# A change to a kernel

A Trainium2 kernel in raw Bass. Each change is traced through the code before it is run; then its result is given, and at the end why.

## The inputs

From the reference program:

~~~python
kernel_name = 'mk_flamingo_gated_d1_seqx_r8_348f5e'
~~~

The reference program's inputs, by name, type and shape:

~~~text
x: float32 [8, 128, 256]
ctx_2048: float32 [8, 128, 256]
g_xattn: float32 [1]
g_ffn: float32 [1]
L0_xattn_ssm_kernel: float32 [16, 256]
L0_xattn_D: float32 [16]
L0_ffn_router_w: float32 [256, 8]
L0_ffn_router_b: float32 [8]
L0_ffn_expert_w: float32 [8, 256, 256]
L0_ffn_expert_b: float32 [8, 256]
L0_ffn_out_w: float32 [256, 256]
L0_ffn_out_b: float32 [256]
~~~

## The kernel

This version passes the check below. Parts that the changes do not touch are left out, as marked.

~~~python
from contextlib import ExitStack
import concourse.bass as bass
from concourse import mybir
F32 = mybir.dt.float32
F32R = mybir.dt.float32r
U32 = mybir.dt.uint32
ALU = mybir.AluOpType
ACT = mybir.ActivationFunctionType
P = 128
HD = 8
HB = HD // 2
EPS = 1e-5
RING = 4
SLOTS = 8
RAW = 4
LOADS = 4
TOEP = ((0, 1), (1, 3), (4, 4), (8, 4), (12, 4))
BY_VECTOR = (0, 8, 13, 15, 18, 23, 24, 28, 30)
HALVED_BY_DVE, HALVED_BY_POOL = (1, 2, 3, 4, 5), (6, 7)
WARM_UP = (12, 1, 6, 1, 5, 5)
SUMS = (16, 18, 19, 21)
HALVES = (15, 15, 17)
ZTS = (27, 29, 30, 31)
ROUTER_SPLIT = 27
X_SCALES, X1_SCALES = 13, 27
ROUTER_REL = 15
WREL = (16, 18, 24, 29)
LATE_SUMS = (1, 2, 3, 4)
LATE_SPLIT = 5
LATE_ZTS = (10, 10, 12, 12)
LATE_ROUTE = 13
MIXED = (13, 15, 19, 21, 23, 25, 29)
PROJECTED = 5
def flamingo_kernel(nc, x, ctx_in, g_xattn, g_ffn, ssm_kernel, ssm_d, router_w, router_b, expert_w, expert_b,
                    out_w, out_b, out):
    B, S, L = x.shape
    H = ssm_kernel.shape[0]
    E = expert_w.shape[0]
    C = L // P
    G = 2
    BG = B // G
    CB = C * BG
    NP = HD * HD - HB * HB
    NPU = HB * HD
    BL = B // LOADS
    EP = E // 2
    assert S == P and H * HD == P and L == C * P and C == 2 and E * 4 * L * 4 <= 16 * 2048
    with ExitStack() as stack:
        def sb(name, shape, dt=F32):
            return stack.enter_context(nc.sbuf_tensor(name, shape, dt))
        def sem(name):
            return stack.enter_context(nc.semaphore(name))
# ... lines 53 to 71 left out
        obias = sb("obias", [P, L])
# ... lines 73 to 79 left out
        tgains = sb("tgains", [P, 2])
        halfg = sb("halfg", [P, 2])
# ... lines 82 to 85 left out
        sumsq = sb("sumsq", [P, 2 * B])
        vareps = sb("vareps", [P, 2 * B])
        rstd = sb("rstd", [P, 2 * B])
        shift = sb("shift", [P, 2 * B])
        qscale = sb("qscale", [P, B])
        junk = sb("junk", [P, 2 * L])
        lg = sb("lg", [P, BG * E])
        top = sb("top", [P, BG * 8])
        topi = sb("topi", [P, BG * 8], U32)
        topf = sb("topf", [P, BG * 2])
        gap = sb("gap", [P, BG])
        tgap = sb("tgap", [P, BG])
        gate2 = sb("gate2", [P, 2 * BG])
        eids = sb("eids", [P, E])
        hit = sb("hit", [P, 2 * BG * E])
        gates_t = sb("gates_t", [P, B * E])
        scratch = nc.dram_tensor("kpad_dram", [H, L + P], F32, kind="Internal").ap()
        xv = x_t[:, :].rearrange("p (b l) -> p b l", b=B)
        cv = ctx_t[:, :].rearrange("p (b l) -> p b l", b=B)
        qv = q_t[:, :].rearrange("p (b l) -> p b l", b=B)
        ctxT = ctxT_t[:, :].rearrange("p (g c b n) -> p g c b n", g=G, c=C, b=BG)
# ... lines 107 to 122 left out
        ow_hi = ow_hi_t[:, :].rearrange("p (c n) -> p c n", c=C)
        ow_lo = ow_lo_t[:, :].rearrange("p (c n) -> p c n", c=C)
        ow = ow_t[:, :].rearrange("p (c n) -> p c n", c=C)
        last_mixT = zq_t[:, 0:C * P]
        lgT_sb = qT_t[0:E, 0:BG * P]
        rw = rw_t[:, :].rearrange("p (c n) -> p c n", c=C)
        lgv = lg[:, :].rearrange("p (b e) -> p b e", b=BG)
        topv = top[:, :].rearrange("p (b e) -> p b e", b=BG)
        topiv = topi[:, :].rearrange("p (b e) -> p b e", b=BG)
        topfv = topf[:, :].rearrange("p (b k) -> p b k", b=BG)
        hitv = hit[:, :].rearrange("p (k b e) -> p k b e", k=2, b=BG)
        gates = gates_t[:, :].rearrange("p (b e) -> p b e", b=B)
        mvv = mv[:, :].rearrange("p (b k) -> p b k", k=2)
        ring = [stack.enter_context(nc.psum_tensor(f"ring{i}", [P, 512], F32)) for i in range(RING)]
        red = [stack.enter_context(nc.psum_tensor(f"red{i}", [P, 512], F32)) for i in range(2)]
        zbank = stack.enter_context(nc.psum_tensor("zbank", [P, 512], F32))
        obank = stack.enter_context(nc.psum_tensor("obank", [P, 512], F32))
        zbanks = (zbank, red[1])
        taps_in = sem("taps_in")
        scratch_written = sem("scratch_written")
        gains_in = sem("gains_in")
        context_in = [sem(f"context_in{i}") for i in range(LOADS)]
        x_in = [sem(f"x_in{i}") for i in range(LOADS)]
        toeplitz_in = [sem(f"toeplitz_in{i}") for i in range(len(TOEP))]
        router_in = sem("router_in")
# ... lines 148 to 152 left out
        out_bias_in = sem("out_bias_in")
# ... lines 154 to 174 left out
        logit_rows_ready = sem("logit_rows_ready")
        experts_ready = sem("experts_ready")
        mixture_transposed = sem("mixture_transposed")
        projected = sem("projected")
        tanh_ready = sem("tanh_ready")
# ... lines 180 to 183 left out
        late_queries_ready = sem("late_queries_ready")
        z_ready = sem("z_ready")
        z_high_ready = sem("z_high_ready")
        weights_high_ready = sem("weights_high_ready")
        out_weights_high_ready = sem("out_weights_high_ready")
        logits_evacuated = sem("logits_evacuated")
        logit_rows_evacuated = sem("logit_rows_evacuated")
        gap_tanh_ready = sem("gap_tanh_ready")
        gelu_ready = sem("gelu_ready")
        mixture_high_ready = sem("mixture_high_ready")
        taps_reversed = sem("taps_reversed")
        dve_products_ready = sem("dve_products_ready")
        dve_halved = sem("dve_halved")
        row_stats_ready = sem("row_stats_ready")
        moments_ready = sem("moments_ready")
        first_variances_ready = sem("first_variances_ready")
        first_query_scales_ready = sem("first_query_scales_ready")
        first_queries_ready = sem("first_queries_ready")
        dve_queries_evacuated = sem("dve_queries_evacuated")
        read_out = sem("read_out")
        x1_ready = sem("x1_ready")
        z_low_ready = sem("z_low_ready")
        router_split_ready = sem("router_split_ready")
        gain_terms_ready = sem("gain_terms_ready")
        tops_ready = sem("tops_ready")
        gap_ready = sem("gap_ready")
        indices_ready = sem("indices_ready")
        gate_pair_ready = sem("gate_pair_ready")
        hits_ready = sem("hits_ready")
        gates_ready = sem("gates_ready")
        mixed_in = sem("mixed_in")
        out_weights_low_ready = sem("out_weights_low_ready")
# ... lines 216 to 218 left out
        BLOCKS = [(b, k) for k in range(EP) for b in range(BG)] + [(b, k) for b in range(BG, B) for k in range(EP)]
        def due(schedule, n):
            return [i for i, at in enumerate(schedule) if at == n]
        def added(b, k):
            return 2 * BLOCKS.index((b, k)) + 2
        def rows(src, b0, n):
            return src[b0:b0 + n].rearrange("b s l -> s b l")
        def load(eng, dst, src, done, i):
            eng.dma_start(dst[:, BL * i:BL * (i + 1), :], rows(src, BL * i, BL)).then_inc(done[i], 16)
        def everywhere(src, offset, n):
            return bass.AP(src.tensor, offset, [[0, P], [1, n]])
        def backwards(tensor, width, offset):
            return bass.AP(tensor, offset + P - 1, [[width, P], [P, C], [-1, P]])
        def raw_weights(sp, e):
            if e >= RAW:
                sp.wait_ge(weights_high_ready, e - RAW + 1)
                sp.wait_ge(weights_low_ready, e - RAW + 1)
            sp.dma_start(raw[:, e % RAW], expert_w[e].rearrange("(c p) n -> p c n", c=C)).then_inc(weights_in[e], 16)
        def raw_bias(sp, e):
            sp.wait_ge(weights_in[e], 16)
            sp.dma_start(raw[P - 1:P, e % RAW, 1, :], expert_b[e:e + 1, :]).then_inc(bias_in[e], 16)
        @block.sync
        def _(sp):
# ... lines 242 to 257 left out
            sp.dma_start(rwlast[:, :], everywhere(router_w, (L - 1) * E, E)).then_inc(router_in, 16)
            sp.dma_start(obias[:, :], everywhere(out_b, 0, L)).then_inc(out_bias_in, 16)
            sp.dma_start(ow, out_w.rearrange("(c p) n -> p c n", c=C)).then_inc(out_weights_in, 16)
            sp.wait_ge(router_in, 32)
# ... lines 262 to 276 left out
        def by_vector(n):
            return n in BY_VECTOR
        def products(eng, n, done):
# ... lines 280 to 291 left out
            eng.tensor_tensor(dst[:, :, NPU:NP].rearrange("p a (i j) -> p a i j", i=HB),
                              upper.unsqueeze(3).to_broadcast([P, CB, HB, HB]),
                              upper.unsqueeze(2).to_broadcast([P, CB, HB, HB]), ALU.mult).then_inc(done, 1)
        def halve_sum(eng, b, done):
            eng.wait_ge(read_out, (b // BG + 1) * H)
            terms = zq[:, b // BG, :, :, :].rearrange("p (c b) i n -> p c b (i n)", c=C)[:, :, b % BG, :]
            eng.tensor_tensor(terms[:, :, 0:HB * P], terms[:, :, 0:HB * P], terms[:, :, HB * P:HD * P],
                              ALU.add).then_inc(done, 1)
        @block.gpsimd
        def _(pool):
            def inverse_std(n):
                pool.tensor_tensor(rstd[:, BG * n:BG * (n + 1)], vareps[:, BG * n:BG * (n + 1)], neghalf[:, :],
                                   ALU.pow).then_inc(inverse_std_ready, 1)
            def scales(n):
                own = slice(BG * n, BG * (n + 1))
                pool.wait_ge(squares_ready, BG * n)
                pool.tensor_scalar(vareps[:, own], sumsq[:, own], 1.0 / L, EPS, ALU.mult,
                                   ALU.add).then_inc(variances_ready, 1)
                pool.wait_ge(variances_ready, n)
                inverse_std(n)
                pool.wait_ge(inverse_std_ready, n + 1)
                scale = rstd[:, own]
                if n == 1:
                    pool.wait_ge(tanh_ready, 1)
                    scale = qscale[:, own]
                    pool.tensor_scalar(scale, rstd[:, own], tgains[:, 0:1], None,
                                       ALU.mult).then_inc(late_query_scales_ready, 1)
                    pool.wait_ge(late_query_scales_ready, 1)
                pool.tensor_tensor(shift[:, own], negmean[:, own], scale, ALU.mult).then_inc(shifts_ready, 1)
            def relative(e):
                if e == 0:
                    pool.wait_ge(last_rows_in, 16)
                pool.wait_ge(bias_in[e], 16)
                r = e % RAW
                pool.tensor_tensor(raw[:, r, 0, :], raw[:, r, 0, :], wlast[:, e, :], ALU.subtract)
                pool.tensor_tensor(raw[0:P - 1, r, 1, :], raw[0:P - 1, r, 1, :], wlast[0:P - 1, e, :],
                                   ALU.subtract).then_inc(weights_relative, 1)
            def weights_low(e):
                pool.wait_ge(weights_high_ready, e + 1)
                pool.tensor_tensor(w_lo[:, :, e, :], raw[:, e % RAW], w_hi[:, :, e, :].bitcast(F32),
                                   ALU.subtract).then_inc(weights_low_ready, 1)
            pool.memset(kpad[:, L:L + P], 0.0).then_inc(constants_ready, 1)
            pool.memset(ident[:, :], 0.0).then_inc(zeroed, 1)
# ... lines 335 to 341 left out
            for n in range(2 * H):
# ... lines 343 to 349 left out
                if n == ROUTER_REL:
                    pool.wait_ge(router_bias_in, 16)
                    pool.tensor_tensor(rw[:, 0], rw[:, 0], rwlast[:, :], ALU.subtract)
                    pool.tensor_tensor(rw[0:P - 1, 1], rw[0:P - 1, 1], rwlast[0:P - 1, :],
                                       ALU.subtract).then_inc(router_relative, 1)
                for i in due(WREL, n):
                    relative(i)
# ... lines 357 to 371 left out
                relative(e)
            scales(3)
            for e in range(first + 2, E):
                weights_low(e)
            for b in range(B):
                if b == 0:
                    pool.wait_ge(gain_terms_ready, 3)
                pool.wait_ge(z_ready, b + 1)
                pool.tensor_tensor(xv[:, b, :], xv[:, b, :], obias[:, :], ALU.add).then_inc(bias_added, 1)
        @block.scalar
        def _(act):
            act.preload_act_table(ACT.Gelu_apprx_tanh)
            for i in range(2):
# ... lines 385 to 389 left out
            def evacuate(dst, banks, ready, done, i):
                act.wait_ge(ready, i + 1)
                g, k = divmod(i, BG // BL)
                act.activation(dst[:, g, :, BL * k:BL * (k + 1), :].rearrange("p c b n -> p c (b n)"),
                               banks[i % 2][:, :].rearrange("p (c n) -> p c n", c=C), ACT.Copy).then_inc(done, 1)
            def statistics(n):
                b, calls = n % B, n - BG
                if n >= B:
                    act.wait_ge(x1_ready, b + 1)
                elif b % BL == 0:
                    act.wait_ge(x_in[b // BL], 16)
                act.activation(junk[:, 0:L], xv[:, b, :], ACT.Identity, scale=-1.0 / L,
                               accum_out=negmean[:, n:n + 1]).then_inc(means_ready, 1)
                act.wait_ge(means_ready, calls + 1)
                if calls:
                    act.wait_ge(squares_ready, calls)
                act.activation(junk[:, L:2 * L], xv[:, b, :], ACT.Square, bias=negmean[:, n:n + 1],
                               accum_out=sumsq[:, n:n + 1]).then_inc(squares_ready, 1)
            def queries(i):
                act.wait_ge(shifts_ready, 1)
                for b in range(BL * i, BL * (i + 1)):
                    act.activation(backwards(q_t, B * L, b * L), xv[:, b, :].rearrange("p (c n) -> p c n", c=C),
                                   ACT.Identity, scale=qscale[:, b:b + 1],
                                   bias=shift[:, b:b + 1]).then_inc(late_queries_ready, 1)
            def split_weights(e):
                act.wait_ge(weights_relative, e + 1)
                act.activation(w_hi[:, :, e, :], raw[:, e % RAW], ACT.Copy).then_inc(weights_high_ready, 1)
            def projection_high():
                act.wait_ge(out_weights_in, 16)
                act.activation(ow_hi_t[:, :], ow_t[:, :], ACT.Copy).then_inc(out_weights_high_ready, 1)
            def normalise(b):
                if b % BG == 0:
                    act.wait_ge(shifts_ready, 2 + b // BG)
                    act.wait_ge(ones_ready, 1)
                act.activation(qv[:, b, 0:L - 1], xv[:, b, 0:L - 1], ACT.Identity, scale=rstd[:, B + b:B + b + 1],
                               bias=shift[:, B + b:B + b + 1]).then_inc(z_ready, 1)
            def z_high(b):
                act.wait_ge(zT_ready, b + 1)
                act.activation(zT_hi[:, b].rearrange("p c n -> p (c n)"), zbanks[b % 2][:, 0:L],
                               ACT.Copy).then_inc(z_high_ready, 1)
            def route(g):
                act.wait_ge(logits_ready, g + 1)
                act.activation(lgT_sb[:, :], red[0][0:E, :], ACT.Copy).then_inc(logits_evacuated, 1)
            def route_columns(g):
                act.wait_ge(logit_rows_ready, g + 1)
                if g:
                    act.wait_ge(gates_ready, g)
                act.activation(lg[:, :], red[1][:, 0:BG * E], ACT.Copy).then_inc(logit_rows_evacuated, 1)
            def route_gap(g):
                act.wait_ge(gap_ready, g + 1)
                act.activation(tgap[:, :], gap[:, :], ACT.Tanh, scale=0.5).then_inc(gap_tanh_ready, 1)
            def activate(n):
                for e, m in ((0, 1), (1, 1)) if n == len(BLOCKS) - 1 else ((0, 2),):
                    act.wait_ge(experts_ready, n + e + 1)
                    y = ring[(n + e) % RING][:, 0:L * m]
                    act.activation(y, y, ACT.Gelu_apprx_tanh).then_inc(gelu_ready, 1)
            def mixed(b):
                act.wait_ge(mixture_transposed, b + 1)
                if b >= 2:
                    act.wait_ge(projected, b - 1)
                act.activation(mixT_hi[:, b % 2], obank[:, 0:C * P], ACT.Copy).then_inc(mixture_high_ready, 1)
            for i in range(2):
                evacuate(ctxT, red, context_transposed, context_evacuated, i)
            act.wait_ge(gains_in, 32)
            act.activation(tgains[:, :], gains[:, :], ACT.Tanh).then_inc(tanh_ready, 1)
            for i in range(2, LOADS):
                evacuate(ctxT, red, context_transposed, context_evacuated, i)
            evacuate(qT, (zbank, obank), queries_transposed, act_queries_evacuated, 0)
            for b in range(BG, B):
                statistics(b)
            for i in range(2, LOADS):
                queries(i)
# ... lines 462 to 472 left out
            for b in range(BG):
                z_high(b)
                if b + 2 < BG:
                    normalise(b + 2)
                if b == 1:
                    split_weights(3)
            projection_high()
            for j, (b, k) in enumerate(BLOCKS):
                activate(j)
                for i in due(LATE_SUMS[1:], j):
                    statistics(B + BG + i + 1)
                if j == LATE_SPLIT:
                    for e in range(len(WREL) + 2, E):
                        split_weights(e)
                if j == 0:
                    route(0)
                    split_weights(len(WREL))
                if j == 1:
                    split_weights(len(WREL) + 1)
                    route_columns(0)
                    statistics(B + BG)
                    route_gap(0)
                if j == LATE_ZTS[0] - 2:
                    normalise(BG)
                    normalise(BG + 1)
                if j == LATE_ZTS[0] - 1:
                    normalise(BG + 2)
                    normalise(BG + 3)
                for i in due(LATE_ZTS, j):
                    z_high(BG + i)
                if j == LATE_ROUTE:
                    route(1)
                if j == LATE_ROUTE + 1:
                    route_columns(1)
                if j == LATE_ROUTE + 2:
                    route_gap(1)
                for i in due(MIXED, j):
                    mixed(i)
            act.wait_ge(mixture_transposed, B)
            act.activation(last_mixT[:, 0:P], obank[:, 0:P], ACT.Copy).then_inc(mixture_high_ready, 1)
        @block.tensor
        def _(pe):
            pe.wait_ge(identity_ready, 1)
            def warm_up(n, bank):
                for _ in range(n):
                    pe.transpose(bank[:, 0:P], ident[:, :], ident[:, :])
            def transposed(src, banks, produced, i):
                for c in range(C):
                    for b in range(BL):
                        last = pe.transpose(banks[i % 2][:, P * (BL * c + b):P * (BL * c + b + 1)],
                                            src[:, BL * i + b, P * c:P * (c + 1)], ident[:, :])
                last.then_inc(produced, 1)
            def context(i):
                pe.wait_ge(context_in[i], 16)
                if i >= 2:
                    pe.wait_ge(context_evacuated, i - 1)
                transposed(cv, red, context_transposed, i)
            def queries(i):
                if i < 2:
                    pe.wait_ge(first_queries_ready, BL * (i + 1))
                else:
                    pe.wait_ge(late_queries_ready, BL * (i - 1))
                if i == 2:
                    pe.wait_ge(act_queries_evacuated, 1)
                if i == 3:
                    pe.wait_ge(dve_queries_evacuated, 1)
                transposed(qv, (zbank, obank), queries_transposed, i)
            def ring_free(n):
                last = n - RING
                if last >= 2 * H:
                    pe.wait_ge(mixed_in, 2 * (last - 2 * H + 1))
                elif last >= 0:
                    pe.wait_ge(read_out, last + 1)
            def convolve(n):
                g, h = divmod(n, H)
# ... lines 548 to 562 left out
            def sum_channels(b):
                g = b // BG
                if b % BG == 0:
                    pe.wait_ge(read_out, (g + 1) * H)
                if b >= 2:
                    pe.wait_ge(x1_ready, b - 1)
                if b == BG:
                    pe.wait_ge(logits_evacuated, 1)
                if b == BG + 1:
                    pe.wait_ge(logit_rows_evacuated, 1)
                n = HD
                if b in HALVED_BY_DVE:
                    pe.wait_ge(dve_halved, HALVED_BY_DVE.index(b) + 1)
                    n = HB
                if b in HALVED_BY_POOL:
                    pe.wait_ge(pool_halved, HALVED_BY_POOL.index(b) + 1)
                    n = HB
                for c in range(C):
                    for i in range(n):
                        last = pe.matmul(red[b % 2][:, P * c:P * (c + 1)], zq[:, g, BG * c + b % BG, i, :], ident[:, :],
                                         is_transpose=True, start=(i == 0), stop=(i == n - 1))
                last.then_inc(summed, 1)
            def z_transposed(b):
                pe.wait_ge(z_ready, b + 1)
                if b >= 2:
                    pe.wait_ge(z_low_ready, b - 1)
                for c in range(C):
                    last = pe.transpose(zbanks[b % 2][:, P * c:P * (c + 1)], qv[:, b, P * c:P * (c + 1)], ident[:, :])
                last.then_inc(zT_ready, 1)
            def route_logits(g):
                pe.wait_ge(router_split_ready, 2)
                pe.wait_ge(z_low_ready, BG * (g + 1))
                pe.wait_ge(x1_ready, BG * (g + 1))
                own = slice(BG * g, BG * (g + 1))
                for c in range(C):
                    for n, (w, z) in enumerate(((rw_hi, zT_hi), (rw_hi, zT_lo), (rw_lo, zT_hi))):
                        last = pe.matmul(red[0][0:E, :], w[:, E * c:E * (c + 1)], z[:, own, c, :],
                                         start=(c == 0 and n == 0), stop=(c == C - 1 and n == 2))
                last.then_inc(logits_ready, 1)
            def route_rows(g):
                pe.wait_ge(logits_evacuated, g + 1)
                for b in range(BG):
                    last = pe.transpose(red[1][:, E * b:E * (b + 1)], lgT_sb[:, P * b:P * (b + 1)], ident[0:E, 0:E])
                last.then_inc(logit_rows_ready, 1)
            def experts(n, b, k):
                ring_free(2 * H + n)
                h = ring[n % RING]
                if b == 0:
                    pe.wait_ge(weights_low_ready, 2 * k + 2)
                for e, m in ((0, 1), (1, 1)) if n == len(BLOCKS) - 1 else ((0, 2),):
                    if e:
                        h = ring[(n + 1) % RING]
                        pe.wait_ge(mixed_in, 2 * (n + 2 - RING))
                    y = h[:, 0:L * m]
                    for c in range(C):
                        hi, lo = zT_hi[:, b, c, :], zT_lo[:, b, c, :]
                        whi = w_hi[:, c, 2 * k + e:2 * k + e + m, :].rearrange("p e n -> p (e n)")
                        wlo = w_lo[:, c, 2 * k + e:2 * k + e + m, :].rearrange("p e n -> p (e n)")
                        pe.matmul(y, hi, whi, start=(c == 0), stop=False)
                        pe.matmul(y, hi, wlo, start=False, stop=False)
                        last = pe.matmul(y, lo, whi, start=False, stop=(c == C - 1))
                    last.then_inc(experts_ready, 1)
            def mix_transposed(b):
                pe.wait_ge(mixed_in, added(b, EP - 1))
                if b:
                    pe.wait_ge(mixture_low_ready, b)
                else:
                    pe.wait_ge(act_queries_evacuated, LOADS - 1)
                for c in range(C):
                    last = pe.transpose(obank[:, P * c:P * (c + 1)], mix[:, b % BG, P * c:P * (c + 1)], ident[:, :])
                last.then_inc(mixture_transposed, 1)
            def last_mixture():
                pe.wait_ge(mixture_low_ready, B - 1)
                for c in range(C):
                    pe.wait_ge(mixed_in, 2 * len(BLOCKS) + c)
                    pe.transpose((obank, red[1])[c][:, 0:P], mix[:, (B - 1) % BG, P * c:P * (c + 1)],
                                 ident[:, :]).then_inc(mixture_transposed, 1)
                pe.wait_ge(y_ready, B - 1)
                pe.wait_ge(mixture_high_ready, B)
                pe.matmul(zbank[:, 0:L], last_mixT[:, 0:P], ow[:, 0, :], start=True, stop=False)
                pe.wait_ge(mixture_low_ready, B)
                pe.matmul(zbank[:, 0:L], last_mixT[:, P:2 * P], ow[:, 1, :], start=False,
                          stop=True).then_inc(projected, 1)
            def project(b):
                if b == 0:
                    pe.wait_ge(out_weights_low_ready, 1)
                if b:
                    pe.wait_ge(y_ready, b)
                pe.wait_ge(mixture_low_ready, b + 1)
                for c in range(C):
                    hi, lo = mixT_hi[:, b % 2, P * c:P * (c + 1)], mixT_lo[:, b % 2, P * c:P * (c + 1)]
                    pe.matmul(zbank[:, 0:L], hi, ow_hi[:, c, :], start=(c == 0), stop=False)
                    pe.matmul(zbank[:, 0:L], hi, ow_lo[:, c, :], start=False, stop=False)
                    last = pe.matmul(zbank[:, 0:L], lo, ow_hi[:, c, :], start=False, stop=(c == C - 1))
                last.then_inc(projected, 1)
            warm_up(WARM_UP[0], ring[RING - 1])
            for i in range(LOADS):
# ... lines 660 to 668 left out
                if n == 15:
                    queries(3)
                for i in due(SUMS, n):
                    sum_channels(i)
                for i in due(ZTS, n):
                    z_transposed(i)
            for j, (b, k) in enumerate(BLOCKS):
                experts(j, b, k)
                for i in due(LATE_SUMS, j):
                    sum_channels(BG + i)
                for i in due(LATE_ZTS, j):
                    z_transposed(BG + i)
                if j == 0:
                    route_logits(0)
                if j == 1:
                    route_rows(0)
                if j == LATE_ROUTE:
                    route_logits(1)
                if j == LATE_ROUTE + 1:
                    route_rows(1)
                for i in due(MIXED, j - PROJECTED):
# ... lines 690 to 696 left out
        def _(dve):
            def statistics(b):
                dve.bn_stats(stats[:, 6 * b:6 * (b + 1)], xv[:, b, :]).then_inc(row_stats_ready, 1)
                dve.wait_ge(row_stats_ready, b + 1)
                dve.bn_aggr(mvv[:, b, :], stats[:, 6 * b:6 * (b + 1)]).then_inc(moments_ready, 1)
            def query_scales():
                dve.wait_ge(inverse_std_ready, 1)
                dve.wait_ge(tanh_ready, 1)
                dve.tensor_scalar(qscale[:, 0:BG], rstd[:, 0:BG], tgains[:, 0:1], None,
                                  ALU.mult).then_inc(first_query_scales_ready, 1)
            def evacuate_queries():
                dve.wait_ge(queries_transposed, 2)
                dve.tensor_copy(qT[:, 0, :, BL:BG, :].rearrange("p c b n -> p c (b n)"),
                                obank[:, :].rearrange("p (c n) -> p c n", c=C)).then_inc(dve_queries_evacuated, 1)
            def queries(i):
                dve.wait_ge(first_query_scales_ready, 1)
                for b in range(BL * i, BL * (i + 1)):
                    dve.tensor_scalar(backwards(q_t, B * L, b * L), xv[:, b, :].rearrange("p (c n) -> p c n", c=C),
                                      mvv[:, b, 0:1], qscale[:, b:b + 1], ALU.subtract,
                                      ALU.mult).then_inc(first_queries_ready, 1)
            def query_products(n):
                g, h = divmod(n, H)
# ... lines 719 to 731 left out
                dve.tensor_tensor(dst[:, :, HB:HD, 0:HB], rows_lo[:, :, :, HB:HD].rearrange("p a i j -> p a j i"), q_hi,
                                  ALU.mult).then_inc(read_out, 1)
            def residual(b):
                dve.wait_ge(summed, b + 1)
                row = xv[:, b, :].rearrange("p (c n) -> p c n", c=C)
                dve.tensor_tensor(row, backwards(red[b % 2], 512, 0), row, ALU.add).then_inc(x1_ready, 1)
            def z_low(b):
                dve.wait_ge(z_high_ready, b + 1)
                dve.tensor_tensor(zT_lo[:, b].rearrange("p c n -> p (c n)"), zbanks[b % 2][:, 0:L],
                                  zT_hi[:, b].rearrange("p c n -> p (c n)").bitcast(F32),
                                  ALU.subtract).then_inc(z_low_ready, 1)
            def projection_low():
                dve.wait_ge(out_weights_high_ready, 1)
                dve.tensor_tensor(ow_lo_t[:, :], ow_t[:, :], ow_hi_t[:, :].bitcast(F32),
                                  ALU.subtract).then_inc(out_weights_low_ready, 1)
            def mix_low(b):
                dve.wait_ge(mixture_high_ready, b + 1)
                dve.tensor_tensor(mixT_lo[:, b % 2], obank[:, 0:C * P], mixT_hi[:, b % 2].bitcast(F32),
                                  ALU.subtract).then_inc(mixture_low_ready, 1)
            def router_split():
                dve.wait_ge(router_relative, 1)
                dve.tensor_copy(rw_hi[:, :], rw_t[:, :]).then_inc(router_split_ready, 1)
                dve.wait_ge(router_split_ready, 1)
                dve.tensor_tensor(rw_lo[:, :], rw_t[:, :], rw_hi[:, :].bitcast(F32),
                                  ALU.subtract).then_inc(router_split_ready, 1)
            def choose(g):
                dve.wait_ge(logit_rows_evacuated, g + 1)
                for b in range(BG):
                    dve.max(topv[:, b, :], lgv[:, b, :]).then_inc(tops_ready, 1)
                dve.wait_ge(tops_ready, BG * (g + 1))
                if g:
                    dve.wait_ge(gap_tanh_ready, g)
                dve.tensor_tensor(gap[:, :], topv[:, :, 0], topv[:, :, 1], ALU.subtract).then_inc(gap_ready, 1)
                for b in range(BG):
                    last = dve.max_index(topiv[:, b, :], topv[:, b, :], lgv[:, b, :])
                last.then_inc(indices_ready, 1)
                dve.wait_ge(indices_ready, 2 * g + 1)
                dve.tensor_copy(topfv, topiv[:, :, 0:2]).then_inc(indices_ready, 1)
            def weigh(g):
                dve.wait_ge(gap_tanh_ready, g + 1)
                dve.wait_ge(gain_terms_ready, 2)
                dve.tensor_scalar(gate2[:, 0:BG], tgap[:, :], halfg[:, 0:1], halfg[:, 0:1], ALU.mult,
                                  ALU.add).then_inc(gate_pair_ready, 1)
                dve.tensor_scalar(gate2[:, BG:2 * BG], tgap[:, :], halfg[:, 1:2], halfg[:, 0:1], ALU.mult,
                                  ALU.add).then_inc(gate_pair_ready, 1)
                dve.wait_ge(indices_ready, 2 * g + 2)
                for k in range(2):
                    dve.tensor_tensor(hitv[:, k], eids[:, :].unsqueeze(1).to_broadcast([P, BG, E]),
                                      topfv[:, :, k:k + 1].to_broadcast([P, BG, E]),
                                      ALU.is_equal).then_inc(hits_ready, 1)
                dve.wait_ge(gate_pair_ready, 2 * g + 2)
                dve.wait_ge(hits_ready, 4 * g + 2)
                for k in range(2):
                    dve.tensor_tensor(hitv[:, k], hitv[:, k],
                                      gate2[:, BG * k:BG * (k + 1)].unsqueeze(2).to_broadcast([P, BG, E]),
                                      ALU.mult).then_inc(hits_ready, 1)
                dve.wait_ge(hits_ready, 4 * g + 4)
                dve.tensor_tensor(gates[:, BG * g:BG * (g + 1), :], hitv[:, 0], hitv[:, 1],
                                  ALU.add).then_inc(gates_ready, 1)
            def accumulate(n, b, k):
                dve.wait_ge(gelu_ready, n + 1)
                if k == 0 and b % BG == 0:
                    dve.wait_ge(gates_ready, b // BG + 1)
                if k == 0 and b >= BG:
                    dve.wait_ge(mixture_transposed, b - BG + 1)
                acc = mix[:, b % BG, :]
                for e in range(2):
                    gate = gates[:, b, 2 * k + e:2 * k + e + 1]
                    if n == len(BLOCKS) - 1 and e == 1:
                        dve.wait_ge(gelu_ready, n + 2)
                        dve.wait_ge(mixed_in, 2 * n + 1)
                        for c in range(C):
                            half = acc[:, P * c:P * (c + 1)]
                            dve.scalar_tensor_tensor(out=half, in0=ring[(n + 1) % RING][:, P * c:P * (c + 1)],
                                                     scalar=gate, in1=half, op0=ALU.mult, op1=ALU.add).then_inc(mixed_in, 1)
                    elif k == 0 and e == 0:
                        dve.tensor_scalar(acc, ring[n % RING][:, 0:L], gate, None, ALU.mult).then_inc(mixed_in, 1)
                    else:
                        dve.wait_ge(mixed_in, 2 * n + 1 if e else added(b, k - 1))
                        dve.scalar_tensor_tensor(out=acc, in0=ring[n % RING][:, L * e:L * (e + 1)], scalar=gate,
                                                 in1=acc, op0=ALU.mult, op1=ALU.add).then_inc(mixed_in, 1)
            def finish(b):
                dve.wait_ge(projected, b + 1)
                dve.wait_ge(bias_added, b + 1)
                dve.tensor_tensor(xv[:, b, :], zbank[:, 0:L], xv[:, b, :], ALU.add).then_inc(y_ready, 1)
            dve.wait_ge(taps_in, 32)
            dve.tensor_copy(kpad[:, 0:L - 1], bass.AP(mix_t, L - 1, [[BG * L, H], [-1, L - 1]]))
            dve.tensor_tensor(kpad[:, L - 1:L], taps[:, 0:1], dcol[:, :], ALU.add).then_inc(taps_reversed, 1)
            for b in range(BG):
                if b % BL == 0:
                    dve.wait_ge(x_in[b // BL], 16)
                statistics(b)
            dve.wait_ge(moments_ready, BG)
            dve.tensor_scalar(vareps[:, 0:BG], mvv[:, :, 1], EPS, None, ALU.add).then_inc(first_variances_ready, 1)
            products(dve, 0, dve_products_ready)
            query_scales()
# ... lines 828 to 838 left out
                for i in due(SUMS, n - 1):
                    residual(i)
                for i in due(ZTS, n):
                    z_low(i)
            for b in HALVED_BY_DVE[len(HALVES):]:
                halve_sum(dve, b, dve_halved)
            projection_low()
            dve.tensor_scalar(halfg[:, 0:1], tgains[:, 1:2], 0.5, None, ALU.mult).then_inc(gain_terms_ready, 1)
            dve.tensor_scalar(halfg[:, 1:2], tgains[:, 1:2], -0.5, None, ALU.mult).then_inc(gain_terms_ready, 1)
            dve.wait_ge(out_bias_in, 16)
            dve.tensor_scalar(obias[:, :], obias[:, :], tgains[:, 1:2], None, ALU.mult).then_inc(gain_terms_ready, 1)
            residual(BG)
            choose(0)
            weigh(0)
            for j, (b, k) in enumerate(BLOCKS):
                for i in due(LATE_SUMS[1:], j):
                    residual(BG + i + 1)
                for i in due(LATE_ZTS, j):
                    z_low(BG + i)
                accumulate(j, b, k)
                if j == LATE_ROUTE + 1:
                    choose(1)
# ... lines 861 to 867 left out
            dve.wait_ge(mixture_transposed, B + 1)
            dve.tensor_copy(last_mixT[:, P:2 * P], red[1][:, 0:P]).then_inc(mixture_low_ready, 1)
            finish(B - 1)
_INS = ["x", "ctx_2048", "g_xattn", "g_ffn", "L0_xattn_ssm_kernel", "L0_xattn_D", "L0_ffn_router_w", "L0_ffn_router_b",
        "L0_ffn_expert_w", "L0_ffn_expert_b", "L0_ffn_out_w", "L0_ffn_out_b"]
def kernel(**inputs):
# ... lines 874 to 879 left out
    for name in _INS:
        a = _np.ascontiguousarray(inputs[name])
        arrays[f"in_{name}"] = a
        args.append(nc.dram_tensor(f"in_{name}", a.shape, _mybir.dt.from_np(a.dtype), kind="ExternalInput").ap())
    shape = inputs["x"].shape
    args.append(nc.dram_tensor("out_0", shape, _mybir.dt.float32, kind="ExternalOutput").ap())
# ... lines 886 to 889 left out
~~~

## The check

Each version is built for the chip and then run in the instruction-level simulator with its race detector on. The run must end, and the outputs must be finite and agree with the reference within bounds. A version can fail by a data race, a semaphore race, a deadlock, NaN or inf, wrong values, a read of memory that it has not written, or a refusal by the build. The simulator fills memory that was never written with NaN and refuses most reads of bytes that still belong to an earlier tile. The race detector takes semaphore waits and drains, with what follows from them, as order. Queue order serves between TensorE's matmuls and transposes, except in the row-tile case below; on another engine it does not order a compute instruction's write after an earlier compute instruction's read, whatever the distance. It also counts as data races, when nothing orders them, two engines on one PSUM bank and 32-partition quadrant, reads included; two matmuls from different row tiles of one tiling mode into one bank and quadrant; and two Pool instructions in which different Q7 cores both read or both write the same 16 partitions, the cores being counted from each operand's start partition. A wait on an engine's compute instruction covers its earlier compute instructions. Most reads of SBUF or PSUM bytes last written under another tensor's name are refused, padding included.

## Change 1, to the kernel above

~~~diff
--- before.py
+++ after.py
@@ -29,6 +29,7 @@
 LATE_SPLIT = 5
 LATE_ZTS = (10, 10, 12, 12)
 LATE_ROUTE = 13
+PROJECTION_SPLIT = 6
 MIXED = (13, 15, 19, 21, 23, 25, 29)
 PROJECTED = 5
 def flamingo_kernel(nc, x, ctx_in, g_xattn, g_ffn, ssm_kernel, ssm_d, router_w, router_b, expert_w, expert_b,
@@ -89,15 +90,13 @@
         shift = sb("shift", [P, 2 * B])
         qscale = sb("qscale", [P, B])
         junk = sb("junk", [P, 2 * L])
-        lg = sb("lg", [P, BG * E])
+        topi = sb("topi", [P, BG * 8], U32)
         top = sb("top", [P, BG * 8])
-        topi = sb("topi", [P, BG * 8], U32)
-        topf = sb("topf", [P, BG * 2])
         gap = sb("gap", [P, BG])
         tgap = sb("tgap", [P, BG])
         gate2 = sb("gate2", [P, 2 * BG])
         eids = sb("eids", [P, E])
-        hit = sb("hit", [P, 2 * BG * E])
+        lesser_t = sb("lesser_t", [P, BG * E])
         gates_t = sb("gates_t", [P, B * E])
         scratch = nc.dram_tensor("kpad_dram", [H, L + P], F32, kind="Internal").ap()
         xv = x_t[:, :].rearrange("p (b l) -> p b l", b=B)
@@ -126,11 +125,9 @@
         last_mixT = zq_t[:, 0:C * P]
         lgT_sb = qT_t[0:E, 0:BG * P]
         rw = rw_t[:, :].rearrange("p (c n) -> p c n", c=C)
-        lgv = lg[:, :].rearrange("p (b e) -> p b e", b=BG)
-        topv = top[:, :].rearrange("p (b e) -> p b e", b=BG)
         topiv = topi[:, :].rearrange("p (b e) -> p b e", b=BG)
-        topfv = topf[:, :].rearrange("p (b k) -> p b k", b=BG)
-        hitv = hit[:, :].rearrange("p (k b e) -> p k b e", k=2, b=BG)
+        tops = top[:, :].rearrange("p (b e) -> p b e", b=BG)
+        lesser = lesser_t[:, :].rearrange("p (b e) -> p b e", b=BG)
         gates = gates_t[:, :].rearrange("p (b e) -> p b e", b=B)
         mvv = mv[:, :].rearrange("p (b k) -> p b k", k=2)
         ring = [stack.enter_context(nc.psum_tensor(f"ring{i}", [P, 512], F32)) for i in range(RING)]
@@ -138,6 +135,11 @@
         zbank = stack.enter_context(nc.psum_tensor("zbank", [P, 512], F32))
         obank = stack.enter_context(nc.psum_tensor("obank", [P, 512], F32))
         zbanks = (zbank, red[1])
+        lgv = red[1][:, 0:BG * E].rearrange("p (b e) -> p b e", b=BG)
+        routing = zbank[:, C * P:2 * C * P]
+        topv = routing[:, 0:BG * 8].rearrange("p (b e) -> p b e", b=BG)
+        topfv = routing[:, BG * 8:BG * 10].rearrange("p (k b) -> p k b", k=2)
+        hitv = routing[:, BG * 10:BG * 10 + 2 * BG * E].rearrange("p (k b e) -> p k b e", k=2, b=BG)
         taps_in = sem("taps_in")
         scratch_written = sem("scratch_written")
         gains_in = sem("gains_in")
@@ -187,8 +189,9 @@
         weights_high_ready = sem("weights_high_ready")
         out_weights_high_ready = sem("out_weights_high_ready")
         logits_evacuated = sem("logits_evacuated")
-        logit_rows_evacuated = sem("logit_rows_evacuated")
         gap_tanh_ready = sem("gap_tanh_ready")
+        half_gains_ready = sem("half_gains_ready")
+        bias_scaled = sem("bias_scaled")
         gelu_ready = sem("gelu_ready")
         mixture_high_ready = sem("mixture_high_ready")
         taps_reversed = sem("taps_reversed")
@@ -204,8 +207,8 @@
         x1_ready = sem("x1_ready")
         z_low_ready = sem("z_low_ready")
         router_split_ready = sem("router_split_ready")
-        gain_terms_ready = sem("gain_terms_ready")
         tops_ready = sem("tops_ready")
+        tops_copied = sem("tops_copied")
         gap_ready = sem("gap_ready")
         indices_ready = sem("indices_ready")
         gate_pair_ready = sem("gate_pair_ready")
@@ -375,7 +378,7 @@
                 weights_low(e)
             for b in range(B):
                 if b == 0:
-                    pool.wait_ge(gain_terms_ready, 3)
+                    pool.wait_ge(bias_scaled, 1)
                 pool.wait_ge(z_ready, b + 1)
                 pool.tensor_tensor(xv[:, b, :], xv[:, b, :], obias[:, :], ALU.add).then_inc(bias_added, 1)
         @block.scalar
@@ -430,14 +433,23 @@
             def route(g):
                 act.wait_ge(logits_ready, g + 1)
                 act.activation(lgT_sb[:, :], red[0][0:E, :], ACT.Copy).then_inc(logits_evacuated, 1)
-            def route_columns(g):
-                act.wait_ge(logit_rows_ready, g + 1)
+            def half_gains():
+                act.wait_ge(tanh_ready, 1)
+                act.activation(halfg[:, 0:1], tgains[:, 1:2], ACT.Copy, scale=0.5).then_inc(half_gains_ready, 1)
+                act.activation(halfg[:, 1:2], tgains[:, 1:2], ACT.Copy, scale=-0.5).then_inc(half_gains_ready, 1)
+            def scale_bias():
+                act.wait_ge(out_bias_in, 16)
+                act.activation(obias[:, :], obias[:, :], ACT.Identity, scale=tgains[:, 1:2]).then_inc(bias_scaled, 1)
+            def route_gates(g):
+                act.wait_ge(gap_ready, g + 1)
+                act.activation(tgap[:, :], gap[:, :], ACT.Tanh, scale=0.5).then_inc(gap_tanh_ready, 1)
+                act.wait_ge(gap_tanh_ready, g + 1)
+                act.wait_ge(half_gains_ready, 2)
                 if g:
                     act.wait_ge(gates_ready, g)
-                act.activation(lg[:, :], red[1][:, 0:BG * E], ACT.Copy).then_inc(logit_rows_evacuated, 1)
-            def route_gap(g):
-                act.wait_ge(gap_ready, g + 1)
-                act.activation(tgap[:, :], gap[:, :], ACT.Tanh, scale=0.5).then_inc(gap_tanh_ready, 1)
+                for k in range(2):
+                    act.activation(gate2[:, BG * k:BG * (k + 1)], tgap[:, :], ACT.Identity, scale=halfg[:, k:k + 1],
+                                   bias=halfg[:, 0:1]).then_inc(gate_pair_ready, 1)
             def activate(n):
                 for e, m in ((0, 1), (1, 1)) if n == len(BLOCKS) - 1 else ((0, 2),):
                     act.wait_ge(experts_ready, n + e + 1)
@@ -452,6 +464,7 @@
                 evacuate(ctxT, red, context_transposed, context_evacuated, i)
             act.wait_ge(gains_in, 32)
             act.activation(tgains[:, :], gains[:, :], ACT.Tanh).then_inc(tanh_ready, 1)
+            half_gains()
             for i in range(2, LOADS):
                 evacuate(ctxT, red, context_transposed, context_evacuated, i)
             evacuate(qT, (zbank, obank), queries_transposed, act_queries_evacuated, 0)
@@ -476,6 +489,8 @@
                     normalise(b + 2)
                 if b == 1:
                     split_weights(3)
+            route(0)
+            scale_bias()
             projection_high()
             for j, (b, k) in enumerate(BLOCKS):
                 activate(j)
@@ -485,13 +500,11 @@
                     for e in range(len(WREL) + 2, E):
                         split_weights(e)
                 if j == 0:
-                    route(0)
                     split_weights(len(WREL))
                 if j == 1:
+                    route_gates(0)
                     split_weights(len(WREL) + 1)
-                    route_columns(0)
                     statistics(B + BG)
-                    route_gap(0)
                 if j == LATE_ZTS[0] - 2:
                     normalise(BG)
                     normalise(BG + 1)
@@ -502,10 +515,8 @@
                     z_high(BG + i)
                 if j == LATE_ROUTE:
                     route(1)
-                if j == LATE_ROUTE + 1:
-                    route_columns(1)
                 if j == LATE_ROUTE + 2:
-                    route_gap(1)
+                    route_gates(1)
                 for i in due(MIXED, j):
                     mixed(i)
             act.wait_ge(mixture_transposed, B)
@@ -569,7 +580,7 @@
                 if b == BG:
                     pe.wait_ge(logits_evacuated, 1)
                 if b == BG + 1:
-                    pe.wait_ge(logit_rows_evacuated, 1)
+                    pe.wait_ge(indices_ready, 1)
                 n = HD
                 if b in HALVED_BY_DVE:
                     pe.wait_ge(dve_halved, HALVED_BY_DVE.index(b) + 1)
@@ -586,6 +597,8 @@
                 pe.wait_ge(z_ready, b + 1)
                 if b >= 2:
                     pe.wait_ge(z_low_ready, b - 1)
+                if b == BG:
+                    pe.wait_ge(gates_ready, 1)
                 for c in range(C):
                     last = pe.transpose(zbanks[b % 2][:, P * c:P * (c + 1)], qv[:, b, P * c:P * (c + 1)], ident[:, :])
                 last.then_inc(zT_ready, 1)
@@ -646,6 +659,7 @@
             def project(b):
                 if b == 0:
                     pe.wait_ge(out_weights_low_ready, 1)
+                    pe.wait_ge(gates_ready, 2)
                 if b:
                     pe.wait_ge(y_ready, b)
                 pe.wait_ge(mixture_low_ready, b + 1)
@@ -672,6 +686,7 @@
                     sum_channels(i)
                 for i in due(ZTS, n):
                     z_transposed(i)
+            route_logits(0)
             for j, (b, k) in enumerate(BLOCKS):
                 experts(j, b, k)
                 for i in due(LATE_SUMS, j):
@@ -679,8 +694,6 @@
                 for i in due(LATE_ZTS, j):
                     z_transposed(BG + i)
                 if j == 0:
-                    route_logits(0)
-                if j == 1:
                     route_rows(0)
                 if j == LATE_ROUTE:
                     route_logits(1)
@@ -755,38 +768,33 @@
                 dve.tensor_tensor(rw_lo[:, :], rw_t[:, :], rw_hi[:, :].bitcast(F32),
                                   ALU.subtract).then_inc(router_split_ready, 1)
             def choose(g):
-                dve.wait_ge(logit_rows_evacuated, g + 1)
+                dve.wait_ge(logit_rows_ready, g + 1)
                 for b in range(BG):
                     dve.max(topv[:, b, :], lgv[:, b, :]).then_inc(tops_ready, 1)
                 dve.wait_ge(tops_ready, BG * (g + 1))
+                dve.tensor_copy(tops, topv).then_inc(tops_copied, 1)
+                dve.wait_ge(tops_copied, g + 1)
                 if g:
                     dve.wait_ge(gap_tanh_ready, g)
-                dve.tensor_tensor(gap[:, :], topv[:, :, 0], topv[:, :, 1], ALU.subtract).then_inc(gap_ready, 1)
+                dve.tensor_tensor(gap[:, :], topv[:, :, 0], tops[:, :, 1], ALU.subtract).then_inc(gap_ready, 1)
                 for b in range(BG):
-                    last = dve.max_index(topiv[:, b, :], topv[:, b, :], lgv[:, b, :])
+                    last = dve.max_index(topiv[:, b, :], tops[:, b, :], lgv[:, b, :])
                 last.then_inc(indices_ready, 1)
-                dve.wait_ge(indices_ready, 2 * g + 1)
-                dve.tensor_copy(topfv, topiv[:, :, 0:2]).then_inc(indices_ready, 1)
+                dve.wait_ge(indices_ready, 3 * g + 1)
+                dve.tensor_copy(topfv.rearrange("p k b -> p b k"), topiv[:, :, 0:2]).then_inc(indices_ready, 1)
+                dve.wait_ge(indices_ready, 3 * g + 2)
+                dve.tensor_tensor(hitv, eids[:, :].unsqueeze(1).unsqueeze(1).to_broadcast([P, 2, BG, E]),
+                                  topfv.unsqueeze(3).to_broadcast([P, 2, BG, E]),
+                                  ALU.is_equal).then_inc(indices_ready, 1)
             def weigh(g):
-                dve.wait_ge(gap_tanh_ready, g + 1)
-                dve.wait_ge(gain_terms_ready, 2)
-                dve.tensor_scalar(gate2[:, 0:BG], tgap[:, :], halfg[:, 0:1], halfg[:, 0:1], ALU.mult,
-                                  ALU.add).then_inc(gate_pair_ready, 1)
-                dve.tensor_scalar(gate2[:, BG:2 * BG], tgap[:, :], halfg[:, 1:2], halfg[:, 0:1], ALU.mult,
-                                  ALU.add).then_inc(gate_pair_ready, 1)
-                dve.wait_ge(indices_ready, 2 * g + 2)
-                for k in range(2):
-                    dve.tensor_tensor(hitv[:, k], eids[:, :].unsqueeze(1).to_broadcast([P, BG, E]),
-                                      topfv[:, :, k:k + 1].to_broadcast([P, BG, E]),
-                                      ALU.is_equal).then_inc(hits_ready, 1)
                 dve.wait_ge(gate_pair_ready, 2 * g + 2)
-                dve.wait_ge(hits_ready, 4 * g + 2)
-                for k in range(2):
-                    dve.tensor_tensor(hitv[:, k], hitv[:, k],
+                dve.wait_ge(indices_ready, 3 * g + 3)
+                for k, weighed in enumerate((hitv[:, 0], lesser)):
+                    dve.tensor_tensor(weighed, hitv[:, k],
                                       gate2[:, BG * k:BG * (k + 1)].unsqueeze(2).to_broadcast([P, BG, E]),
                                       ALU.mult).then_inc(hits_ready, 1)
-                dve.wait_ge(hits_ready, 4 * g + 4)
-                dve.tensor_tensor(gates[:, BG * g:BG * (g + 1), :], hitv[:, 0], hitv[:, 1],
+                dve.wait_ge(hits_ready, 2 * g + 2)
+                dve.tensor_tensor(gates[:, BG * g:BG * (g + 1), :], hitv[:, 0], lesser,
                                   ALU.add).then_inc(gates_ready, 1)
             def accumulate(n, b, k):
                 dve.wait_ge(gelu_ready, n + 1)
@@ -842,15 +850,13 @@
                     z_low(i)
             for b in HALVED_BY_DVE[len(HALVES):]:
                 halve_sum(dve, b, dve_halved)
-            projection_low()
-            dve.tensor_scalar(halfg[:, 0:1], tgains[:, 1:2], 0.5, None, ALU.mult).then_inc(gain_terms_ready, 1)
-            dve.tensor_scalar(halfg[:, 1:2], tgains[:, 1:2], -0.5, None, ALU.mult).then_inc(gain_terms_ready, 1)
-            dve.wait_ge(out_bias_in, 16)
-            dve.tensor_scalar(obias[:, :], obias[:, :], tgains[:, 1:2], None, ALU.mult).then_inc(gain_terms_ready, 1)
-            residual(BG)
             choose(0)
             weigh(0)
             for j, (b, k) in enumerate(BLOCKS):
+                if j == LATE_SUMS[0]:
+                    residual(BG)
+                if j == PROJECTION_SPLIT:
+                    projection_low()
                 for i in due(LATE_SUMS[1:], j):
                     residual(BG + i + 1)
                 for i in due(LATE_ZTS, j):
~~~

### Trace

**1. The diff, hunk by hunk.**
- `PROJECTION_SPLIT = 6` is added.
- SBUF `lg`, `topf` and `hit` go, `lesser_t` comes, and `topi` moves.
- `lgv` becomes a view of `red[1]`. `topv`, `topfv` and `hitv` become views of `zbank[:, 256:512]`. `tops` is the SBUF copy.
- Semaphores: `logit_rows_evacuated` and `gain_terms_ready` go. `half_gains_ready`, `bias_scaled` and `tops_copied` come.
- Pool waits on `bias_scaled`.
- ACT gains `half_gains`, `scale_bias` and `route_gates`. `route(0)` moves before the block loop.
- PE: `sum_channels(5)` waits `indices_ready` 1, `z_transposed(4)` waits `gates_ready` 1, `project(0)` waits `gates_ready` 2. `route_logits(0)` precedes the loop and `route_rows(0)` sits at j=0.
- DVE: `choose` and `weigh` are rewritten. `residual(BG)` moves to j=1 and `projection_low` to j=6.

**2. Sizes.** LOADS=4 and the HALVED indices give B=8, BG=4, BL=2. The 32 steps in BY_VECTOR and SUMS give H=16. The assert allows E up to 8, and MIXED reaching 29 fits E=8, EP=4, 32 blocks. `routing` needs 32 + 8 + 64 = 104 columns of 256. The three views occupy 0:32, 32:40 and 40:104, so they are disjoint.

**3. Operand rules in choose and weigh.** The Trainium skill's PSUM page says a VectorE instruction may take one tensor input from PSUM, a second reading as zeros, and that writes need 4-byte dtypes.
- `gap` reads `topv` (PSUM) and `tops` (SBUF): one.
- `max_index` takes `tops` (SBUF) and `lgv` (PSUM).
- `hitv` takes `eids` (SBUF) and `topfv` (PSUM).
- Both products take `hitv` and SBUF `gate2`.
- The last add takes `hitv[:, 0]` and SBUF `lesser`.

Every PSUM output is F32, and the U32 indices are converted into F32. The `is_equal` has three free dimensions (2, 4, 8), as `products` has with `[P, CB, HB, HB]`. Each instruction is legal.

**4. Values.** `topfv` is laid out (k b), and the copy writes it through `"p k b -> p b k"` from `topiv[:, :, 0:2]`, so index k of batch b lands correctly. `hitv[k,b,e]` compares e with it. ACT makes `halfg` = h and -h. `gate2` for k=0 is tgap·h+h and for k=1 is -tgap·h+h, the former formula. The bias is still multiplied by `tgains[:, 1:2]`.

**5. zbank for g=0.** Does DVE scratch in columns 256 and up meet PE or ACT on the same bank? `z_transposed(0)` and `(2)` write zbank. `choose(0)` starts after `dve.wait_ge(logit_rows_ready, 1)`. PE's `route_rows(0)` follows `route_logits(0)`, which waits `z_low_ready` 4, and each `z_low` waits its `z_high`. So all ACT reads are over. The next PE write to zbank is `z_transposed(4)` at j=10, which now has `pe.wait_ge(gates_ready, 1)`. The final add is the last zbank access of `weigh(0)`.

**6. zbank for g=1.** `choose(1)` runs at DVE j=14. `route_logits(1)` waits `z_low_ready` 8, so transposes 4 and 6 have been consumed. The next PE user is `project`. With `due(MIXED, j - PROJECTED)` the first is at j=18, and `pe.wait_ge(gates_ready, 2)` stands in it. Later projects and `last_mixture` follow in PE order. A `start=True` clears bits for the bank and not data, and the scratch is dead by then. The call of `weigh(1)` is in left-out lines, but `accumulate(16)` already requires `gates_ready` 2, so its place cannot depend on project(0) at PE j=18. No cycle shows.

**7. red[1].** `lgv` is now read by DVE directly. `route_rows(0)` writes after `z_low_ready` 4. The next writer, `sum_channels(5)` at j=2, waits `indices_ready` 1, carried by the last `max_index`, and that covers the `max` instructions. For g=1, `z_transposed(7)` was consumed before `route_logits(1)`. The next red[1] write is in `last_mixture` after `mixed_in` 64, far behind `choose(1)` in DVE.

**8. red[0] and lgT_sb, moved earlier.** `route_logits(0)` writes red[0] after `x1_ready` 4, so residual(2) has read it. `sum_channels(4)` keeps `logits_evacuated` 1. `lgT_sb` aliases qT columns 0:512 on E partitions, inside g=0 (1024 columns). Its visible readers are the DVE query products with n<16. `query_products` is partly left out, but `z_low(3)` at n=31 follows them, and `z_low_ready` 4 reaches ACT through `logits_ready`. That chain orders the write. `route(1)` writes after `logits_ready` 2, which covers PE's `route_rows(0)` reads.

**9. Same-engine reuse on DVE across g.**
- `topv` was read by the `tops` copy (`tops_copied` waited) and by `gap`. `gap_ready` 1 goes to ACT and returns by `gate_pair_ready` 2 in `weigh(0)`.
- `tops` was read by `gap` and `max_index`; `indices_ready` 1 is waited.
- `topi` is covered by `indices_ready` 2 and `topfv` by 3.
- `hitv` and `lesser` are read by the add; `accumulate(0)` waits `gates_ready` 1.
- `gap` is rewritten after `gap_tanh_ready` 1.

Counts per g are three for `indices_ready`, two for `hits_ready` and two for `gate_pair_ready`, matching 3g+1, 3g+2, 3g+3 and 2g+2.

**10. ACT reuse.** `route_gates(1)` writes `tgap` before its `gates_ready` wait. Can it meet ACT's own g=0 reads of `tgap`? It waits `gap_ready` 2. DVE issues that after `weigh(0)` waited `gate_pair_ready` 2, which completes those reads. `gate2` is rewritten after `gates_ready` 1. `halfg` reads follow `half_gains_ready` 2, and its writes follow `tanh_ready` 1.

**11. Removed waits.** Pool lost the order from `gain_terms_ready` 3. It reads `obias` after `bias_scaled`. Its write of xv[b] follows `z_ready`, and normalisation depends on statistics that wait `x1_ready`, so residual reads precede it. DVE lost `out_weights_high_ready` before `choose(0)`; does `eids` still have order? Its writer is not printed. If it is Pool's early setup, `experts(0)` waits `weights_low_ready` 2 before `route_rows(0)`, which orders it for DVE.

**12. Deadlock walk.** PE: route_logits(0) needs z_low 4, x1 4 and the router split, all in the DVE loop (`ROUTER_SPLIT` is 27). ACT `route(0)` comes after its four `z_high`, then `scale_bias` and `projection_high` need only DMAs. PE j=0 issues experts(0), then rows. DVE chooses, ACT j=1 runs `route_gates(0)` after activate(1), and experts(1) needs only `read_out`. DVE weighs, accumulates 0, then at j=1 waits `summed` 5, from PE j=1 `sum_channels(4)`, whose four DVE halves are done before the loop. ACT's `statistics(12)` then gets `x1_ready` 5. At j=2 sum 5 has `indices_ready`, at j=3 sum 6 needs `x1_ready` 5, and at j=4 experts needs `mixed_in` 2. All are met.

**13. projection_low at j=6.** It waits `out_weights_high_ready`. The first reader, `project(0)`, waits `out_weights_low_ready` at about j=18. PE and DVE do not wait on each other there.

**14. Weighing.** No fault was found. The riskiest access is routing scratch in zbank beside PE transposes and projections. It is closed by `pe.wait_ge(gates_ready, 1)` at b == BG and `pe.wait_ge(gates_ready, 2)` in `project(0)`. The unseen place of `weigh(1)` and the unseen writer of `eids` leave a small doubt. The forecast is a pass.

Verdict before the run: it passes the check (chance of passing: 87 in 100).

### Result

The version passed the check. It also gave the right result on a Trainium2 chip.

## Why change 1 passed

A near version failed with a data race:

~~~text
PsumBankConflict: PSUM bank conflict (core 0): DVE WRITE(obank) and the earlier PE WRITE(obank) both use PSUM bank 7, partitions 0-31, and nothing orders them: the earlier instruction is PE instruction #361 and engine DVE is only synchronized with PE instructions through #353.
Prior Instruction I-1036 :  PE Matmult out=[dt.float32@obank_set+128:[[512, 128], [1, 128]]] in=[dt.float32@ident_set:[[128, 128], [1, 128]], dt.float32@mix_t_set+384:[[1024, 128], [1, 128]]] start_tensor_calc=True stop_tensor_calc=True is_transpose=True tile_size=(128, 128) tile_position=(0, 0)  update:S[mixture_transposed]++1
[cut]
~~~

From that version to this one:

~~~diff
--- before.py
+++ after.py
@@ -137,5 +137,5 @@
         zbanks = (zbank, red[1])
         lgv = red[1][:, 0:BG * E].rearrange("p (b e) -> p b e", b=BG)
-        routing = obank[:, C * P:2 * C * P]
+        routing = zbank[:, C * P:2 * C * P]
         topv = routing[:, 0:BG * 8].rearrange("p (b e) -> p b e", b=BG)
         topfv = routing[:, BG * 8:BG * 10].rearrange("p (k b) -> p k b", k=2)
@@ -598,4 +598,6 @@
                 if b >= 2:
                     pe.wait_ge(z_low_ready, b - 1)
+                if b == BG:
+                    pe.wait_ge(gates_ready, 1)
                 for c in range(C):
                     last = pe.transpose(zbanks[b % 2][:, P * c:P * (c + 1)], qv[:, b, P * c:P * (c + 1)], ident[:, :])
@@ -658,4 +660,5 @@
                 if b == 0:
                     pe.wait_ge(out_weights_low_ready, 1)
+                    pe.wait_ge(gates_ready, 2)
                 if b:
                     pe.wait_ge(y_ready, b)
~~~

The easiest place to break was the routing scratch of `choose(1)`. It shares a PSUM bank with TensorE work, and a bank and quadrant counts as one place even where the columns differ. The task's check states this, and the Trainium skill's PSUM page calls the same overlap a hardware error.

In the near version `routing` lay in `obank`. The PE write named in the message goes to `obank` column 128 and reads `mix_t` at 384 = 256 + 128. That is the c=1 transpose of `mix_transposed`, for slot 1, so likely b=1. The message does not name the DVE instruction. It is likely a write of `topv`, `topfv` or `hitv` in the second routing round, where DVE was synchronized with PE only through #353, short of #361.

The passing version puts `routing` in `zbank`. Before `choose(1)`, `route_logits(1)` waits `z_low_ready` 8, so the transposes there have been consumed. The next PE user, `project(0)`, is held by `pe.wait_ge(gates_ready, 2)`. In the first round, `pe.wait_ge(gates_ready, 1)` holds `z_transposed(4)`. The final add that increments `gates_ready` is the last routing access of its round. `mix_transposed` keeps `obank` without any DVE scratch in it. Removing only one of the two waits is not run.

The trace in hindsight. Steps 5 and 6 decided it: `gates_ready` 1 guards `z_transposed(4)`, and `gates_ready` 2 guards `project(0)` at j = 13 + 5 = 18. The scratch recounts to 32 + 8 + 64 = 104 columns of 256. In step 7 the `red[1]` write has its own wait at `mixed_in` 65, which lies after the 64 named. Step 6 rested on the left-out call of `weigh(1)` and the partly printed loop that issues `project`. Step 8 rested on the partly printed `query_products`, and step 11 on the unprinted writer of `eids`. The simulator pass settles those doubts for this program's check. On the chip, the run shows only that this version gave the right result.

To carry over. When VectorE scratch moves into a PSUM bank that TensorE also uses, list every TensorE write to that bank before and after each round of scratch use, and find a wait for both sides, since disjoint columns give no protection.
